# A change to a kernel

A Trainium2 kernel in raw Bass. Each change is traced through the code before it is run; then its result is given, and at the end why.

## The inputs

From the reference program:

~~~python
kernel_name = 'mk_gnn_preln_d4_gnn_r16_a83d61'
~~~

The reference program's inputs, by name, type and shape:

~~~text
x: float32 [3125, 128]
src: int32 [50000]
dst: int32 [50000]
edge_weight: float32 [50000]
L0_gnn_W0: float32 [128, 64]
L0_gnn_b0: float32 [64]
L0_gnn_W1: float32 [128, 64]
L0_gnn_b1: float32 [64]
L0_gnn_fc0: float32 [64, 1]
L0_gnn_bf0: float32 [1]
L0_gnn_fc1: float32 [64, 1]
L0_gnn_bf1: float32 [1]
L1_gnn_W_lin: float32 [128, 128]
L1_gnn_b_lin: float32 [128]
L1_gnn_W_att: float32 [256, 4]
L1_gnn_b_att: float32 [4]
L2_gnn_Wq1: float32 [128, 512]
L2_gnn_bq1: float32 [512]
L2_gnn_Wk1: float32 [128, 512]
L2_gnn_bk1: float32 [512]
L2_gnn_Wv1: float32 [128, 512]
L2_gnn_bv1: float32 [512]
L2_gnn_Ws1: float32 [128, 512]
L2_gnn_bs1: float32 [512]
L2_gnn_Wq2: float32 [512, 256]
L2_gnn_bq2: float32 [256]
L2_gnn_Wk2: float32 [512, 256]
L2_gnn_bk2: float32 [256]
L2_gnn_Wv2: float32 [512, 256]
L2_gnn_bv2: float32 [256]
L2_gnn_Ws2: float32 [512, 128]
L2_gnn_bs2: float32 [128]
L3_gnn_ln_gamma: float32 [128]
L3_gnn_ln_beta: float32 [128]
L3_gnn_W: float32 [128, 256]
L3_gnn_b: float32 [128]
~~~

## The kernel

This version passes the check below. Parts that the changes do not touch are left out, as marked.

~~~python
import concourse.bass as bass
from concourse import mybir
from contextlib import ExitStack
class Steps:
    def __init__(self, eng, sem, i, per, first=0):
        self.eng, self.sem, self.start, self.per, self.n = eng, sem, i * per + first, per, 0
    def did(self, ins):
        self.n += 1
        ins.then_inc(self.sem, 1)
    def link(self, ins):
        self.did(ins)
        self.eng.wait_ge(self.sem, self.start + self.n)
    def end(self):
        assert self.n == self.per, (self.n, self.per)
def gnn_stack(nc, a, out):
    f32, bf16, i32 = mybir.dt.float32, mybir.dt.bfloat16, mybir.dt.int32
    ALU, ACT, AX = mybir.AluOpType, mybir.ActivationFunctionType, mybir.AxisListType.X
    ds = bass.ds
    x_in, src_in, dst_in, w_in = a["x"], a["src"], a["dst"], a["edge_weight"]
    P, F = 128, 128
    N, E = x_in.shape[0], src_in.shape[0]
    NB = -(-N // P)
    NFULL = N // P
    NREST = N - NFULL * P
    NP = NB * P
    J = 400
    EP = E // J
    HU = 8
    QU = 4
    S4 = 4
    U = S4 * HU
    G = -(-(E // P + NB) // U)
    T = G * U
    TQ = T // 4
    TP = T + 1 + (P * J - E) // P
# ... lines 36 to 39 left out
    NG = J // HU
    NS = 5
    JQ = J // 4
    assert EP * J == E and CH * CB == NB and NG % NS == 0 and NG % 2 == 0 and G * U >= (E + NB * (P - 1)) // P
    ctx = ExitStack()
    with ctx:
        def sb(name, shape, dt=f32):
            return ctx.enter_context(nc.sbuf_tensor(name, shape, dt))
        def sem(name):
            return ctx.enter_context(nc.semaphore(name))
        def dram(name, shape, dt=f32):
            return nc.dram_tensor(name, shape, dt, kind="Internal").ap()
        RW = (3, 2)
        rec_dram = [dram("rec_by_src", [P * TP, RW[0]]), dram("rec_by_dst", [P * TP, RW[1]])]
        loT_dram = [dram("loT_src", [J, P], bf16), dram("loT_dst", [J, P], bf16)]
        relT_dram = [dram("relT_by_src", [T, P], bf16), dram("relT_by_dst", [T, P], bf16)]
        dloT_dram = dram("dloT_by_src", [T, P], bf16)
        pos_dram = dram("softmax_by_position", [T * P, 8])
        t_v0 = dram("t_v0", [NP, F])
        t_v1 = dram("t_v1", [NP, 65])
        t_xl = dram("t_xl", [NP, 140])
        t_h2 = dram("t_h2", [NP, F])
# ... lines 62 to 67 stand in the diff
        h2T = sb("h2T", [P, NP])
        rec = [sb("rec_s", [P, T, RW[0]]), sb("rec_d", [P, T, RW[1]])]
        blk = [sb("block_of_tile_s", [P, T], i32), sb("block_of_tile_d", [P, T], i32)]
        alpha = sb("alpha", [P, T, 4])
        ident = sb("ident", [P, P])
        iota_f = sb("iota_f", [P, P])
        pidx = sb("pidx", [P, 1])
        WORK = 11264
        work = sb("work", [P, WORK])
        zero_s = sb("zero_s", [P, P], bf16)
        def view(base, at, shape, dt=f32):
# ... lines 79 to 82 left out
            v = base[:, at:at + words]
# ... lines 84 to 90 left out
        def carve(at, shape, dt=f32):
            return view(work, at, shape, dt)
        accf = acc[:, :, :].rearrange("p a b -> p (a b)")
        bigf = big[:, :, :].rearrange("p a b -> p (a b)")
        ring = carve(0, [U, F])
        ring140 = carve(0, [U, 140])
        ring256 = carve(0, [U, 256])
        oh = carve(4480, [2 * HU, P])
        ohm = carve(6528, [2 * HU, P], bf16)
        ohTb = carve(7552, [2, HU * P], bf16)
        w3b = carve(8576, [T, 3], bf16)
        wrest = carve(9216, [T])
        zero_b = carve(9664, [512], bf16)
        relB = carve(10240, [2, HU * P], bf16)
        ohT = carve(8192, [2, HU * P])
        ohTq = carve(4480, [2, HU * P], bf16)
        ohw = carve(4480, [4, 512])
# ... lines 108 to 116 left out
        relw = sb("relw", [P, 2, HU, 5])
# ... lines 118 to 211 left out
        rec_s_words = rec[0][:, :, :].rearrange("p t w -> p (t w)")
# ... lines 213 to 239 left out
        s_cst = sem("constants_ready")
        s_x = sem("x_loaded")
        s_xz = sem("x_zeroed")
        s_key = sem("edges_loaded")
        s_w0 = sem("weights0_loaded")
        s_pad = sem("pads_set")
        s_filled = sem("rec_dram_filled")
        s_sc = [sem(f"scattered{k}") for k in range(NS)]
        s_cp = sem("scatter_slots_filled")
        s_scd = sem("scatter_order_done")
        s_gate = sem("pool_gate")
        s_rec = sem("rec_back")
        s_relf = sem("rel_compact")
        s_relp = sem("rel_transposed")
        s_rele = sem("rel_evac")
        s_relw = sem("rel_written")
        s_rowsB = [sem("key_rows0"), sem("key_rows1")]
# ... lines 257 to 262 stand in the diff
        s_wTe = sem("weights_transposed_copied")
        NWT = 38
        block = ctx.enter_context(nc.Block())
        NLN = 9
        VAR = 6
        NE = 15
        N1 = NLN + 3
        N2 = NLN
        N2B = 3 * CB
        N3 = 2 * NLN + 4
        DONE, at_ = {}, 0
        for stage, per in (("n0", NLN), ("l0e", 2 * NE), ("n1", N1), ("n2", N2), ("n2b", N2B), ("n3", N3), ("n4", 2)):
            DONE[stage] = at_
            at_ += CH * per
        def table_rows(t, i):
            return t[ds(i * CN, CN), :].rearrange("(b p) f -> p b f", p=P)
        made = {}
        def ph(name):
# ... lines 281 to 287 stand in the diff
        RING = {"L0h2": 0, "L1C": 1, "L2A": 2, "L2C": 3, "L2D": 4, "L2F": 5}
        CLOSED = {"L0h1": 1, "L0h2": 2, "L1C": 3, "L2F": 4, "L3": 5}
        KEPT = {"L0h1": 1, "L1C": 2, "L2C": 3}
        SCORED = {"L1": 1, "L2A": 2, "L2D": 3}
        TURNED = {"n0": 0, "n1": CH + 1, "n2": 2 * (CH + 1), "n3": 3 * (CH + 1), "n4": 4 * (CH + 1)}
        ROOTS = {"n0": 0, "n1": CH, "n2": 2 * CH, "n3": 3 * CH}
        HT = {"n0": 0, "n1": CH, "n2": 2 * CH, "n3": 3 * CH, "n4": 4 * CH}
        MM = {"n0": 0, "n1": CH + 1, "n3": 2 * CH + 1, "n4": 3 * CH + 1}
        STORED = {"n0": 0, "n2": CH + 1, "n2b": 2 * CH + 2, "n3": 3 * CH + 3}
# ... lines 297 to 302 stand in the diff
            return EARLIER.get(name, 0) * G * S4 + half_no(i, h)
        def sig(name, what):
            return ph(SHARED.get(name, name) + what)
        def credit(eng, name, what, n):
            if name not in EARLIER:
                eng.sem_inc(sig(name, what), n)
        def gathered(name, i):
            return (rounds[name] * G + i + 1) * HU * 16
        def rel_count(name, i, h):
            return (rel_rounds[name] * G * 2 + i * 2 + h // 2 + 1) * 16
        def loaded_blocks(engine, o, i, h):
            return [b for c in (0, QU) for b in nc.values_load_multi_w_load_instructions(
                blk[o][0:1, ds(i * U + h * HU + c, QU)], engines=[engine], min_val=0, max_val=NB - 1,
                skip_runtime_bounds_check_because="the sort counts block ends and takes the minimum with NB - 1")[1]]
        def tiles_of(i, h):
            return ds(i * U + h * HU, HU)
        def each_half(eng, half):
            with eng.Fori(0, G) as i:
                for h in range(S4):
                    half(i, h)
        def ahead(eng, first, then):
            first(0, 0)
            with eng.Fori(0, G - 1) as i:
                for h in range(S4):
                    first(*((i, h + 1) if h < S4 - 1 else (i + 1, 0)))
                    then(i, h)
            for h in range(S4):
                if h < S4 - 1:
                    first(G - 1, h + 1)
                then(G - 1, h)
        def bases_of(i, s):
            return before_tile[:, :, ds(i * 2 * HU + s * HU, HU)].rearrange("p b k -> p k b")
        @block.sync
        def _(sp):
# ... lines 337 to 345 left out
            def key_rows(o):
                sp.wait_ge(ph("keyT_written"), 16 * o + 16)
                with sp.Fori(0, NG // 2) as i:
                    for s in (0, 1):
                        sp.wait_ge(ph("key_rows_used"), o * NG + i * 2 + s + 1)
                        at = ds(i * 2 * HU + s * HU, HU)
                        sp.dma_start(loB[:, s, :], loT_dram[o][at, :].rearrange("t e -> (t e)").partition_broadcast(P)).then_inc(s_rowsB[s], 16)
# ... lines 353 to 358 left out
            for n, nm in enumerate(("b0", "b1", "fc0", "fc1")):
                v = a["L0_gnn_" + nm]
                v = v if n < 2 else v.rearrange("a b -> (a b)")
                sp.dma_start(brow[:, n // 2, (n % 2) * 64:(n % 2) * 64 + 64], v.partition_broadcast(P)).then_inc(s_w0, 16)
            for n in (0, 1):
                sp.dma_start(bf_b[:, n:n + 1], a[f"L0_gnn_bf{n}"].partition_broadcast(P)).then_inc(s_w0, 16)
# ... lines 365 to 390 left out
            def records_back(o):
                sp.wait_ge(s_scd, o + 1)
                sp.dma_start(rec[o][:, :, :].rearrange("p t w -> p (t w)"),
                             rec_dram[o].rearrange("(p t) w -> p (t w)", p=P)[:, 0:T * RW[o]]).then_inc(s_rec, 16)
            def rel_rows_out(o):
                sp.wait_ge(s_rele, 2 if o == 0 else 3)
                sp.dma_start(relT_dram[o].rearrange("(q r) e -> r q e", q=4), relTs[0:TQ, :, :]).then_inc(s_relw, 16)
                if o == 0:
                    sp.dma_start(dloT_dram.rearrange("(q r) e -> r q e", q=4), dloTs[0:TQ, :, :]).then_inc(s_relw, 16)
            def rel_rows(name, o):
                used = ph("rel_used")
                if name == "L1":
                    sp.sem_inc(used, 2)
                with sp.Fori(0, G) as i:
                    for h in range(S4):
                        sp.wait_ge(used, rel_rounds[name] * G * S4 + half_no(i, h) + 1)
                        rows_h = relT_dram[o][tiles_of(i, h), :].rearrange("t e -> (t e)")
                        sp.dma_start(relB[:, h % 2, :], rows_h.partition_broadcast(P)).then_inc(s_relB[h % 2], 16)
                        if name == "L1":
                            dlo_h = dloT_dram[tiles_of(i, h), :].rearrange("t e -> (t e)")
                            sp.dma_start(dloB[:, h % 2, :], dlo_h.partition_broadcast(P)).then_inc(s_dloB[h % 2], 16)
            def node_table(name, table, tile):
                with sp.Fori(0, CH) as i:
# ... lines 414 to 419 left out
            sp.wait_ge(ph("kept"), KEPT["L0h1"])
# ... lines 421 to 424 left out
            rel_rows("L1", 0)
            records_back(1)
            sp.wait_ge(ph("scored"), SCORED["L1"])
            sp.dma_start(pos_dram.rearrange("(r x) f -> r (x f)", x=XR), shown[0:TQ, :, :].rearrange("p x f -> p (x f)")).then_inc(ph("pos_written"), 16)
            rel_rows_out(1)
            sp.wait_ge(ph("node_values"), NB * 16)
            sp.dma_start(t_xl.rearrange("(b p) f -> p b f", p=P)[:, :, F:F + 12], node1[:, :, 0:12]).then_inc(ph("xl_table"), 16)
            sp.wait_ge(s_relw, 48)
            rel_rows("L1C", 1)
            sp.wait_ge(ph("kept"), KEPT["L1C"])
            for i in range(CH):
                sp.wait_ge(ph("node_filled"), FILLED["n2"] + i + 1)
                sp.dma_start(table_rows(t_h2, i), hs2[i % 2]).then_inc(ph("n2_table"), 16)
# ... lines 438 to 449 stand in the diff
                sp.dma_start(table_rows(t_v2, i), kv[:, :, 256:512]).then_inc(ph("n2b_table"), 16)
                sp.wait_ge(ph("n2b_table"), i * 32 + 32)
                sp.sem_inc(ph("node_stored"), 1)
            sp.wait_ge(ph("stage_free"), FREE["n2b"])
            rel_rows("L2D", 1)
            node_table("n3", t_h3, vs)
            sp.wait_ge(ph("final"), 1)
            sp.dma_start(out[0:NFULL * P, :].rearrange("(b p) f -> p b f", p=P), x[:, 0:NFULL, :]).then_inc(s_out, 16)
# ... lines 458 to 460 left out
        def _(pool):
            nc.gpsimd.memset(ident[:, :], 0.0).then_inc(s_cst, 1)
            nc.gpsimd.memset(lower, 1.0).then_inc(s_cst, 1)
            nc.gpsimd.iota(iota_f[:, :], [[1, P]], base=0, channel_multiplier=0, allow_small_or_imprecise_dtypes=True).then_inc(s_cst, 1)
            nc.gpsimd.iota(pidx[:, :], [[0, 1]], base=0, channel_multiplier=1, allow_small_or_imprecise_dtypes=True).then_inc(s_cst, 1)
            nc.gpsimd.iota(bval, [[1, 26]], base=0, channel_multiplier=0, allow_small_or_imprecise_dtypes=True).then_inc(s_cst, 1)
            nc.gpsimd.iota(iotaT, [[1, T]], base=0, channel_multiplier=0, allow_small_or_imprecise_dtypes=True).then_inc(s_cst, 1)
            nc.gpsimd.iota(padb, [[3, J]], base=T * P - EP, channel_multiplier=1, allow_small_or_imprecise_dtypes=True).then_inc(s_cst, 1)
# ... lines 469 to 474 left out
            def gate(s, n):
                pool.wait_ge(s, n)
                pool.sem_inc(s_gate, 1)
            def scatter(o):
                def slots(i, h, free):
                    if free:
                        pool.wait_ge(s_sc[h], (o * (NG // NS) + i) * HU * 16)
                        pool.sem_inc(s_gate, 1)
                    pool.wait_ge(ph("rows_ready"), o * NG + i * NS + h + 1)
                    pool.sem_inc(s_gate, 1)
                    j = i * NS * HU + h * HU
                    at = slice(h * HU, (h + 1) * HU)
                    nc.gpsimd.tensor_copy(sc_idx[:, at], rowI[o][:, ds(j, HU)]).then_inc(s_cp, 1)
                    nc.gpsimd.tensor_copy(sc_rec[o][:, at, :], recE[o][:, ds(j, HU), :]).then_inc(s_cp, 1)
# ... lines 489 to 493 left out
                def group(i, h, nxt, free):
                    gate(s_cp, (o * NG + i * NS + h) * 2 + 2)
                    send(h, range(0, QU))
                    if nxt:
                        slots(*nxt, free)
                    send(h, range(QU, HU))
                last = NG // NS - 1
# ... lines 501 to 503 left out
                with pool.Fori(1, last) as i:
# ... lines 505 to 508 left out
                for h in range(NS):
                    gate(s_sc[h], (o + 1) * (NG // NS) * HU * 16)
                pool.sem_inc(s_scd, 1)
            def gathers(name, o, table, width, landing):
                r = rounds[name]
                if name in RING and RING[name] == 0:
                    pool.sem_inc(ph("ring_free"), S4)
                def slots(i, h, again):
                    if again:
                        pool.wait_ge(s_gath[h], (r * G + i) * HU * 16)
                        pool.sem_inc(s_gate, 1)
                    nc.gpsimd.tensor_copy(idx_slot[:, h * HU:(h + 1) * HU],
                                          rec[o][:, tiles_of(i, h), 0].bitcast(i32)).then_inc(ph("indices"), 1)
                def fetch(h, ks):
                    for k in ks:
                        nc.gpsimd.indirect_dma_start(
                            landing[:, h * HU + k, 0:width], None, table,
                            bass.IndirectOffsetOnAxis(ap=idx_slot[:, h * HU + k:h * HU + k + 1], axis=0)).then_inc(s_gath[h], 16)
                def half(i, h, nxt, again):
# ... lines 528 to 533 stand in the diff
                    if nxt:
                        slots(*nxt, again)
                    fetch(h, range(QU, HU))
                slots(0, 0, r > 0)
                for h in range(S4):
                    half(0, h, (0, h + 1) if h < S4 - 1 else (1, 0), r > 0 or h == S4 - 1)
                with pool.Fori(1, G - 1) as i:
                    for h in range(S4):
                        half(i, h, (i, h + 1) if h < S4 - 1 else (i + 1, 0), True)
                for h in range(S4):
                    half(G - 1, h, (G - 1, h + 1) if h < S4 - 1 else None, True)
            gate(s_filled, 32)
            scatter(0)
            gate(s_rec, 16)
            gate(ph("n0_table"), CH * 16)
            gate(ph("rows_ready"), 2 * NG)
            gathers("L0h1", 0, t_v0, 128, ring)
            gate(ph("v1_table"), 16)
            gathers("L0h2", 0, t_v1, 65, ring)
            scatter(1)
            gate(ph("pos_written"), 16)
            for b in range(NB):
                nc.gpsimd.indirect_dma_start(
                    node1[:, b, 4:12], None, pos_dram,
                    bass.IndirectOffsetOnAxis(ap=node_pos[:, b:b + 1], axis=0)).then_inc(ph("node_values"), 16)
            gate(ph("xl_table"), 32)
            gathers("L1C", 1, t_xl, 140, ring140)
# ... lines 561 to 568 stand in the diff
            gate(ph("scored"), SCORED["L2D"])
            gathers("L2F", 1, t_v2, 256, ring256)
            gate(ph("n3_table"), 16 * CH)
            gate(ph("stage_free"), FREE["n3"])
            gathers("L3", 1, t_h3, F, ring)
        @block.vector
        def _(dve):
            V = nc.vector
            flow = Steps(dve, ph("flow"), 0, 0)
            link = flow.link
            def bc(v, n):
                return v.unsqueeze(len(v.shape)).to_broadcast(list(v.shape) + [n])
# ... lines 581 to 605 left out
            def high_one_hots(o, i, s):
                return V.tensor_tensor(ohhi[:, s, :].rearrange("p (k b) -> p k b", b=NB),
                                       bc(hiF[o][:, ds(i * 2 * HU + s * HU, HU)], NB),
                                       bval[:, 0:NB].unsqueeze(1).to_broadcast([P, HU, NB]), ALU.is_equal)
            def count_tiles(o):
                with dve.Fori(0, NG // 2) as i:
                    for s in (0, 1):
                        dve.wait_ge(ph("counted"), o * NG + i * 2 + s + 1)
# ... lines 614 to 628 left out
                dve.wait_ge(ph("counts_kept"), (o + 1) * NG + 2)
# ... lines 630 to 640 left out
            def rows_of_edges(o):
                def low(i, s):
                    g = o * NG + i * 2 + s
                    dve.wait_ge(s_rowsB[s], (o * (NG // 2) + i + 1) * 16)
                    dve.wait_ge(ph("found"), g + 1)
                    V.tensor_scalar(ohTl[:, s, :], loB[:, s, :], pidx[:, 0:1], None, ALU.is_equal).then_inc(ph("key_rows_used"), 1)
# ... lines 647 to 652 left out
                def mask(i, s):
                    g = o * NG + i * 2 + s
                    dve.wait_ge(ph("compared"), g + 1)
                    V.tensor_tensor(earlier[:, s, :].rearrange("p (k e) -> p k e", e=P), psf[:, s * 1024:s * 1024 + HU * P].rearrange("p (k e) -> p k e", e=P),
                                    lower.unsqueeze(1).to_broadcast([P, HU, P]), ALU.mult).then_inc(ph("masked"), 1)
                def then(i, s):
# ... lines 659 to 673 left out
                    V.scalar_tensor_tensor(rowI[o][:, ds(i * 2 * HU + s * HU, HU)], low_, float(TP), high_, ALU.mult, ALU.add).then_inc(ph("rows_ready"), 1)
# ... lines 675 to 704 left out
            def one_hots(out_t, o, i, h):
                return V.tensor_tensor(out_t, rec[o][:, tiles_of(i, h), 1:2].to_broadcast([P, HU, P]),
                                       iota_f[:, :].unsqueeze(1).to_broadcast([P, HU, P]), ALU.is_equal)
            def sweep_one_hots(name, o, weighted):
                def half(i, h):
                    dve.wait_ge(sig(name, "_product"), nth(name, i, h) + 1)
                    s = h % 2
                    at = slice(s * HU, (s + 1) * HU)
                    if weighted:
                        one_hots(ohm[:, at, :], o, i, h).then_inc(sig(name, "_plain"), 1)
                        dve.wait_ge(sig(name, "_plain"), nth(name, i, h) + 1)
                        w = rec[o][:, tiles_of(i, h), 2:3].to_broadcast([P, HU, P])
                        V.tensor_tensor(oh[:, at, :], ohm[:, at, :], w, ALU.mult).then_inc(sig(name, "_onehot"), 1)
                    else:
                        one_hots(oh[:, at, :], o, i, h).then_inc(sig(name, "_onehot"), 1)
                each_half(dve, half)
            def records(o):
                dve.wait_ge(s_rec, 16 * (o + 1))
                V.tensor_copy(blk[o][:, :], mapI[o]).then_inc(s_relf, 1)
                V.tensor_copy(relF, rec[o][:, :, 1]).then_inc(s_relf, 1)
# ... lines 725 to 732 left out
            with dve.Fori(0, CH) as i:
                s = Steps(dve, ph("node_dve"), i, NLN, DONE["n0"])
                dve.wait_ge(ph("node_turned"), TURNED["n0"] + i + 1)
                layer_norm(s, x[:, ds(i * CB, CB), :], lambda: dve.wait_ge(ph("node_root"), ROOTS["n0"] + i + 1))
# ... lines 737 to 755 left out
            dve.wait_ge(ph("closed"), CLOSED["L0h1"])
# ... lines 757 to 760 left out
            dve.wait_ge(ph("closed"), CLOSED["L0h2"])
# ... lines 762 to 803 left out
            with dve.Fori(0, CH) as i:
                s = Steps(dve, ph("node_dve"), i, N1, DONE["n1"])
                dve.wait_ge(ph("node_turned"), TURNED["n1"] + i + 1)
                layer_norm(s, x[:, ds(i * CB, CB), :], lambda: dve.wait_ge(ph("node_root"), ROOTS["n1"] + i + 1))
# ... lines 808 to 826 left out
            def rel_one_hots(name, i, h, dst):
                dve.wait_ge(s_relB[h % 2], rel_count(name, i, h))
                return V.tensor_scalar(dst, relB[:, h % 2, :], pidx[:, 0:1], None, ALU.is_equal)
            def scores_first(i, h):
                s = h % 2
                dve.wait_ge(s_dloB[s], (i * 2 + h // 2 + 1) * 16)
                dve.wait_ge(ph("L1_found"), half_no(i, h) + 1)
                V.tensor_scalar(ohTd[:, s, :], dloB[:, s, :], pidx[:, 0:1], None, ALU.is_equal)
                rel_one_hots("L1", i, h, ohTr[:, s, :]).then_inc(ph("L1_onehot"), 1)
                dve.wait_ge(ph("L1_onehot"), half_no(i, h) + 1)
                dve.sem_inc(ph("rel_used"), 1)
                hi = ohhi1[:, s, :].rearrange("p (k b) -> p k b", b=26)[:, :, 0:NB]
                V.tensor_tensor(hi, bc(dhiF[:, tiles_of(i, h)], NB),
                                bval[:, 0:NB].unsqueeze(1).to_broadcast([P, HU, NB]), ALU.is_equal).then_inc(ph("L1_high"), 1)
# ... lines 841 to 930 left out
            dve.sem_inc(ph("scored"), 1)
            records(1)
            def looked_up(name, i, h):
                v = looked[:, h % 2, :].rearrange("p (k f) -> p k f", f=4)
                dve.wait_ge(sig(name, "_looked"), half_no(i, h) + 3)
                V.tensor_reduce(v, ps[:, 7, 0:HU * 12].rearrange("p (k c f) -> p k f c", c=3, f=4), AX,
                                ALU.add).then_inc(ph(name + "_read"), 1)
                dve.wait_ge(ph(name + "_read"), half_no(i, h) + 2)
                return v
            def messages_first(i, h):
                s = h % 2
                dve.wait_ge(ph("L1C_looked"), half_no(i, h) + 1)
                rel_one_hots("L1C", i, h, ohTb[:, s, :]).then_inc(ph("rel_used"), 1)
                dve.wait_ge(ph("L1C_product"), half_no(i, h) + 1)
                one_hots(oh[:, s * HU:(s + 1) * HU, :], 1, i, h).then_inc(ph("L1C_onehot"), 1)
            def messages(i, h):
# ... lines 947 to 949 left out
                dve.wait_ge(s_gath[h], gathered("L1C", i))
# ... lines 951 to 955 left out
                dve.wait_ge(ph("L1C_exp"), half_no(i, h) + 1)
# ... lines 957 to 966 left out
            dve.wait_ge(ph("closed"), CLOSED["L1C"])
# ... lines 968 to 980 left out
            def keep_n2(i):
# ... lines 982 to 985 left out
                V.tensor_tensor(node1[:, i * CB:(i + 1) * CB, 0:4], ps[:, 7, 0:CB * 4].rearrange("p (b f) -> p b f", f=4),
                                qk_rows[:, :, F].unsqueeze(1).to_broadcast([P, CB, 4]), ALU.add).then_inc(ph("n2_evac"), 1)
# ... lines 988 to 996 left out
            def scores_l2a(i, h, nxt):
                s = h % 2
                m = half_no(i, h)
                sl = slice(s * HU, (s + 1) * HU)
                def total(k):
                    dve.wait_ge(sig("L2A", "_multiplied"), m * HU + k + 5)
                    V.tensor_reduce(aS[:, s * HU + k, 0:2], prod[:, k % 4, 0:2 * P].rearrange("p (h c) -> p h c", h=2), AX,
                                    ALU.add).then_inc(sig("L2A", "_reduced"), 1)
                dve.wait_ge(s_gath[h], gathered("L2A", i))
                for k in range(HU):
                    dve.wait_ge(sig("L2A", "_q"), m * HU + k + 1)
                    q = ps[:, k % 4, :].rearrange("p (h c) -> p h c", h=4)
                    g = ring[:, h * HU + k, :].unsqueeze(1).to_broadcast([P, 4, F])
                    dve.wait_ge(ph("L2A_summed"), m * HU + k + 1)
                    dve.wait_ge(sig("L2A", "_reduced"), m * HU + k + 1)
                    V.tensor_tensor(prod[:, k % 4, :].rearrange("p (h c) -> p h c", h=4), q, g, ALU.mult).then_inc(sig("L2A", "_multiplied"), 1)
                    if k > 0:
                        total(k - 1)
                    if k == 3 and nxt:
                        one_hots_l2a(*nxt)
                total(HU - 1)
                dve.sem_inc(ph("ring_free"), 1)
                pl = looked_up("L2A", i, h)
                dve.wait_ge(ph("L2A_summed"), m * HU + HU + 4)
                dve.wait_ge(sig("L2A", "_reduced"), m * HU + HU + 4)
                V.tensor_tensor(alpha[:, tiles_of(i, h), :], aS[:, sl, :], pl, ALU.add).then_inc(sig("L2A", "_scored"), 1)
            def one_hots_l2a(i, h):
                s = h % 2
                dve.wait_ge(sig("L2A", "_looked"), half_no(i, h) + 1)
                rel_one_hots("L2A", i, h, ohTq[:, s, :])
                rel_one_hots("L2A", i, h, ohT[:, s, :]).then_inc(ph("rel_used"), 1)
            def with_next(eng, half):
                with eng.Fori(0, G - 1) as i:
                    for h in range(S4):
                        half(i, h, (i, h + 1) if h < S4 - 1 else (i + 1, 0))
                for h in range(S4):
                    half(G - 1, h, (G - 1, h + 1) if h < S4 - 1 else None)
            one_hots_l2a(0, 0)
            with_next(dve, scores_l2a)
            dve.wait_ge(sig("L2A", "_scored"), G * S4 + 2)
# ... lines 1037 to 1054 stand in the diff
                    part = acc[:, ds(blocks[k], 1), :]
                    V.tensor_tensor(part, part, ps[:, k % 4, :].unsqueeze(1), ALU.add).then_inc(ph("L2C_added"), 1)
                for k in range(HU):
# ... lines 1058 to 1065 stand in the diff
                for k in (HU - 2, HU - 1):
                    dve.wait_ge(ph("L2C_added"), m * HU + k + 4)
# ... lines 1068 to 1075 stand in the diff
            link(V.tensor_scalar(bl2[:, 0:256], bl2[:, 0:256], ROOTD, None, ALU.mult))
            dve.sem_inc(ph("node_stored"), 1)
            for i in range(CH):
                s = Steps(dve, ph("node_dve"), i, N2B, DONE["n2b"])
                for b in range(CB):
                    dve.wait_ge(ph("n2b_mm"), (i * CB + b) + 1)
                    if b == 0:
                        dve.wait_ge(ph("node_stored"), STORED["n2b"] + i + 1)
                    pa, pb = ps[:, 6 * ((i * CB + b) % 2), :], ps[:, 6 * ((i * CB + b) % 2) + 1, :]
                    s.did(V.scalar_tensor_tensor(q2[:, ds(i * CB + b, 1), :], pa[:, 0:256].unsqueeze(1), ROOTD, bl2[:, 0:256].unsqueeze(1),
# ... lines 1086 to 1088 left out
                    V.tensor_tensor(s2[:, ds(i * CB + b, 1), :], pb[:, 256:384].unsqueeze(1), bl2[:, 768:896].unsqueeze(1),
# ... lines 1090 to 1094 left out
            def one_hots_l2d(i, h):
                dve.wait_ge(sig("L2D", "_looked"), nth("L2D", i, h) + 1)
                rel_one_hots("L2D", i, h, ohT[:, h % 2, :]).then_inc(ph("rel_used"), 1)
            def scores_l2d(i, h, nxt):
                s = h % 2
                m = nth("L2D", i, h)
                sl = slice(s * HU, (s + 1) * HU)
                def total(k):
                    dve.wait_ge(sig("L2D", "_multiplied"), m * HU + k + 5)
                    V.tensor_reduce(aS[:, s * HU + k, 0:2], ps[:, k % 4, 0:2 * P].rearrange("p (h c) -> p h c", h=2), AX,
                                    ALU.add).then_inc(sig("L2D", "_reduced"), 1)
                dve.wait_ge(s_gath[h], gathered("L2D", i))
                for k in range(HU):
                    dve.wait_ge(sig("L2D", "_q"), m * HU + k + 1)
                    q = ps[:, k % 4, 0:2 * P]
                    V.tensor_tensor(q, q, ring256[:, h * HU + k, :], ALU.mult).then_inc(sig("L2D", "_multiplied"), 1)
                    if k > 0:
                        total(k - 1)
                    if k == 3 and nxt:
                        one_hots_l2d(*nxt)
                total(HU - 1)
                dve.sem_inc(ph("ring_free"), 1)
                dve.wait_ge(sig("L2D", "_reduced"), m * HU + HU + 4)
                V.tensor_copy(alpha[:, tiles_of(i, h), 0:2], aS[:, sl, 0:2]).then_inc(sig("L2D", "_scored"), 1)
            one_hots_l2d(0, 0)
            with_next(dve, scores_l2d)
            dve.wait_ge(sig("L2D", "_scored"), 2 * G * S4 + 2)
            dve.sem_inc(ph("scored"), 1)
            softmax(2, 1, 2, False)
            dve.wait_ge(ph("sm_back"), 6)
            link(V.memset(zero_b, 0.0))
            dve.sem_inc(ph("sums_zero"), 1)
            def mix(i, h):
# ... lines 1128 to 1130 left out
                one_hots(ohv[:, s * HU:(s + 1) * HU, :], 1, i, h).then_inc(ph("L2F_onehot"), 1)
                V.tensor_copy(relw[:, s, :, 1:3], alpha[:, tiles_of(i, h), 0:2]).then_inc(ph("L2F_weights"), 1)
# ... lines 1133 to 1139 left out
                dve.sem_inc(ph("ring_free"), 1)
            each_half(dve, mix)
            dve.wait_ge(ph("closed"), CLOSED["L2F"])
# ... lines 1143 to 1172 left out
            dve.wait_ge(ph("closed"), CLOSED["L3"])
# ... lines 1174 to 1186 left out
        def _(act):
            A = nc.scalar
            act.sem_inc(ph("counts_kept"), 2)
            def keep_counts(o):
                act.wait_ge(ph("keyT_turned"), o + 1)
                A.activation(loTs[0:JQ, :, :].rearrange("p q e -> p (q e)"), ps[0:JQ, 7, :], ACT.Copy).then_inc(ph("keyT_copied"), 1)
                with act.Fori(0, NG // 2) as i:
                    for s in (0, 1):
                        act.wait_ge(ph("counted"), o * NG + i * 2 + s + 3)
                        A.activation(counts[:, :, ds(i * 2 * HU + s * HU, HU)],
                                     ps[:, 4 + s, 0:HU * NB].rearrange("p (k b) -> p b k", b=NB), ACT.Copy).then_inc(ph("counts_kept"), 1)
            def high_bases(o):
                act.wait_ge(ph("bases"), o + 1)
                with act.Fori(0, NG // 2) as i:
                    for s in (0, 1):
                        act.wait_ge(ph("found"), o * NG + i * 2 + s + 1)
# ... lines 1203 to 1253 left out
            def softmax(n, H, show, factor=1.0):
# ... lines 1255 to 1262 left out
                if not show:
                    for h in range(H):
                        act.wait_ge(ph("sm_returned"), (0, 0, 4)[n] + h + 1)
                        A.activation(alpha[:, :, h].rearrange("p (r q) -> p q r", q=4),
                                     ps[:, h, 0:T].rearrange("p (q r) -> p q r", q=4), ACT.Copy, scale=factor).then_inc(ph("sm_back"), 1)
# ... lines 1268 to 1271 left out
            def exp_l1c(i, h):
                act.wait_ge(ph("L1C_dve"), half_no(i, h) * 5 + 3)
                A.activation(pE[:, h % 2, :, 0:4], zE[:, h % 2, :, :], ACT.Exp).then_inc(ph("L1C_exp"), 1)
            each_half(act, exp_l1c)
# ... lines 1276 to 1280 left out
            def sum_heads(i, h):
                s = h % 2
                m = half_no(i, h)
                act.wait_ge(sig("L2A", "_scored"), m + 1)
                for k in range(HU):
                    act.wait_ge(sig("L2A", "_multiplied"), m * HU + k + 5)
                    for hd in (2, 3):
                        q = prod[:, k % 4, hd * P:(hd + 1) * P]
                        ins = A.activation(q, q, ACT.Copy, accum_out=aS[:, s * HU + k, hd:hd + 1])
                    ins.then_inc(ph("L2A_summed"), 1)
            act.sem_inc(sig("L2A", "_scored"), 2)
            each_half(act, sum_heads)
            softmax(1, 4, False)
            def weigh_heads(i, h):
# ... lines 1295 to 1304 stand in the diff
            each_half(act, weigh_heads)
            def keep_flags(i):
                act.wait_ge(ph("n2b_fl"), i + 1)
                A.activation(flT[0:12, i % 2, :], psf[0:12, 1024:1024 + CN], ACT.Copy).then_inc(ph("n2b_flT"), 1)
            act.wait_ge(ph("kept"), KEPT["L2C"])
            keep_flags(0)
            for i in range(CH):
                for h in range(4):
                    act.wait_ge(ph("n2b_o"), i * 4 + h + 1)
                    at = 2048 - 1024 * (h % 2)
                    A.activation(h1T[:, h, :], psf[:, at:at + CN], ACT.Relu, bias=bs1T[:, h:h + 1]).then_inc(ph("n2b_h1"), 1)
# ... lines 1316 to 1318 left out
            def scale_l2f(i, h):
                s = h % 2
                m = half_no(i, h)
                act.wait_ge(ph("L2F_weights"), m + 1)
                act.wait_ge(s_gath[h], gathered("L2F", i))
                for k in range(HU):
                    act.wait_ge(ph("L2F_taken"), m * HU + k + 1)
                    A.activation(mixed[:, k % 4, :], ring256[:, h * HU + k, 0:F], ACT.Copy,
                                 scale=relw[:, s, k, 1:2]).then_inc(ph("L2F_scaled"), 1)
            each_half(act, scale_l2f)
# ... lines 1329 to 1331 left out
            with act.Fori(0, CH) as i:
# ... lines 1333 to 1338 left out
            with act.Fori(0, CH) as i:
# ... lines 1340 to 1343 left out
        def _(pe):
            M = nc.tensor
            def count(o):
# ... lines 1347 to 1351 left out
                with pe.Fori(0, NG // 2) as i:
                    for s in (0, 1):
                        pe.wait_ge(ph("tile_keys"), o * NG + i * 2 + s + 1)
                        pe.wait_ge(ph("counts_kept"), o * NG + i * 2 + s + 1)
# ... lines 1356 to 1365 left out
            def find(o):
                def compare(i, s):
# ... lines 1368 to 1370 left out
                    for k in range(HU):
                        at = s * 1024 + k * P
# ... lines 1373 to 1398 left out
                M.matmul(ps[:, 7, 0:T], ones[0:NB, :], flagT[0:NB, :], start=True, stop=True).then_inc(ph("map_ready"), 1)
# ... lines 1400 to 1404 left out
            def sweep_sums(name, o, width, degrees=False):
# ... lines 1406 to 1409 left out
                def half(i, h):
                    blocks = loaded_blocks(mybir.EngineType.PE, o, i, h)
                    pe.wait_ge(sig(name, "_onehot"), nth(name, i, h) + 1)
                    pe.wait_ge(s_gath[h], gathered(name, i))
# ... lines 1414 to 1421 left out
                    if name in RING:
                        pe.wait_ge(product, nth(name, i, h) + 3)
                        pe.sem_inc(ph("ring_free"), 1)
# ... lines 1425 to 1461 left out
            pe.wait_ge(ph("kept"), KEPT["L0h1"])
# ... lines 1463 to 1487 left out
            for h in range(4):
                at = ps[:, 7, h * 129:(h + 1) * 129] if h < 3 else ps[:, 6, 0:129]
                M.matmul(at, wqT[:, h, :], wkT[:, h, :], start=True, stop=True)
            for h in range(4):
                at = ps[:, 5, h * 129:(h + 1) * 129] if h < 3 else ps[:, 6, 129:258]
# ... lines 1493 to 1507 left out
            def score(i, h):
# ... lines 1509 to 1513 left out
                for k in range(HU):
                    bank, at = 2 * s + k // 4, (k % 4) * 104
# ... lines 1516 to 1522 left out
            def softmax(n, H, show):
# ... lines 1524 to 1533 left out
                M.transpose(ps[0:H, 5, P:P + TQ], keyR[0:TQ, XR - 1:XR].to_broadcast([TQ, H]), ident[0:TQ, 0:TQ]).then_inc(ph("sm_ends_turned"), 1)
# ... lines 1535 to 1548 left out
            def look_up(name, i, h, blocks, one_hots):
                pe.wait_ge(ph("rel_used"), rel_rounds[name] * G * S4 + half_no(i, h) + 3)
                pe.wait_ge(ph(name + "_read"), half_no(i, h) + 1)
# ... lines 1552 to 1562 left out
            for what in ("_product", "_looked"):
                pe.sem_inc(ph("L1C" + what), 2)
# ... lines 1565 to 1568 left out
            def sums_c(i, h):
# ... lines 1570 to 1578 left out
                pe.sem_inc(ph("ring_free"), 1)
            ahead(pe, look_c, sums_c)
            open_sums(7, False).then_inc(ph("closed"), 1)
            pe.wait_ge(ph("kept"), KEPT["L1C"])
# ... lines 1583 to 1598 left out
            pe.sem_inc(sig("L2A", "_looked"), 2)
            pe.sem_inc(ph("L2A_summed"), 4)
            pe.sem_inc(sig("L2A", "_multiplied"), 4)
            pe.sem_inc(sig("L2A", "_reduced"), 4)
            def queries_l2a(i, h):
                s = h % 2
                m = half_no(i, h)
                blocks = blocks_of(1, i, h)
                pe.wait_ge(ph("rel_used"), rel_rounds["L2A"] * G * S4 + m + 3)
                for k in range(HU):
                    pe.wait_ge(sig("L2A", "_multiplied"), m * HU + k + 1)
                    M.matmul(ps[:, k % 4, :].unsqueeze(1), ohT[:, s, k * P:(k + 1) * P], big[:, ds(blocks[k], 1), :],
                             start=True, stop=True).then_inc(sig("L2A", "_q"), 1)
                look_up("L2A", i, h, blocks, ohTq)
            each_half(pe, queries_l2a)
            softmax(1, 4, False)
            pe.sem_inc(ph("L2C_product"), 4)
            pe.sem_inc(ph("L2C_added"), 4)
# ... lines 1617 to 1624 stand in the diff
                    M.matmul(ps[:, k % 4, :], ring[:, h * HU + k, :], ohw[:, k % 4, :], start=True, stop=True).then_inc(ph("L2C_product"), 1)
                pe.wait_ge(ph("L2C_product"), m * HU + HU + 4)
                pe.sem_inc(ph("ring_free"), 1)
            each_half(pe, values_l2c)
            def turn_flags(i):
                for b in range(CB):
                    last = M.transpose(psf[0:12, 1024 + b * P:1024 + (b + 1) * P], flags[:, i * CB + b, :], ident[:, :])
                last.then_inc(ph("n2b_fl"), 1)
            pe.wait_ge(ph("flags_ready"), 1)
            pe.wait_ge(ph("kept"), KEPT["L2C"])
# ... lines 1635 to 1659 left out
            def queries_l2d(i, h):
                s = h % 2
                m = nth("L2D", i, h)
                blocks = blocks_of(1, i, h)
                pe.wait_ge(ph("rel_used"), rel_rounds["L2D"] * G * S4 + half_no(i, h) + 3)
                for k in range(HU):
                    pe.wait_ge(sig("L2D", "_reduced"), m * HU + k + 1)
                    last = M.matmul(ps[:, k % 4, 0:256].unsqueeze(1), ohT[:, s, k * P:(k + 1) * P], q2[:, ds(blocks[k], 1), :],
                                    start=True, stop=True)
                    last.then_inc(sig("L2D", "_q"), 1)
                pe.wait_ge(sig("L2D", "_q"), m * HU + HU)
                pe.sem_inc(sig("L2D", "_looked"), 1)
# ... lines 1672 to 1674 left out
            pe.wait_ge(ph("sm_back"), 6)
# ... lines 1676 to 1718 left out
~~~

## The check

Each version is built for the chip and then run in the instruction-level simulator with its race detector on. The run must end, and the outputs must be finite and agree with the reference within bounds. A version can fail by a data race, a semaphore race, a deadlock, NaN or inf, wrong values, a read of memory that it has not written, or a refusal by the build. The simulator fills memory that was never written with NaN and refuses most reads of bytes that still belong to an earlier tile.

## Change 1, to the kernel above

~~~diff
--- before.py
+++ after.py
@@ -62,6 +62,7 @@
         t_k2 = dram("t_k2", [NP, 256])
         t_v2 = dram("t_v2", [NP, 256])
         t_h3 = dram("t_h3", [NP, F])
+        rows_h2 = dram("rows_of_h2_by_position", [P, T * F])
         x = sb("x_nodes", [P, NB, F])
         acc = sb("acc", [P, NB, 512])
         big = sb("big", [P, NB, 512])
@@ -257,6 +258,8 @@
         s_relB = [sem("rel_rows0"), sem("rel_rows1")]
         s_dloB = [sem("dlo_rows0"), sem("dlo_rows1")]
         s_gath = [sem(f"gathered{k}") for k in range(S4)]
+        s_copied = [sem(f"rows_copied{k}") for k in range(S4)]
+        s_load = [sem(f"rows_loaded{k}") for k in range(S4)]
         s_out = sem("out_written")
         s_wt = sem("weights_loaded")
         s_wT = sem("weights_transposed")
@@ -281,7 +284,7 @@
             if name not in made:
                 made[name] = sem(name)
             return made[name]
-        rounds = {n: r for r, n in enumerate(("L0h1", "L0h2", "L1C", "L2A", "L2C", "L2D", "L2F", "L3"))}
+        rounds = {n: r for r, n in enumerate(("L0h1", "L0h2", "L1C", "L2A", "L2D", "L2F", "L3"))}
         rel_rounds = {n: r for r, n in enumerate(("L1", "L1C", "L2A", "L2D"))}
         EARLIER = {"L0h2": 1, "L3": 2, "L2D": 1}
         SHARED = {"L0h1": "sum", "L0h2": "sum", "L3": "sum", "L2A": "dot", "L2D": "dot"}
@@ -297,6 +300,7 @@
         FILLED = {"n2": 0, "n2b": CH, "n3": 2 * CH}
         FREE = {"n2": 1, "n2b": 2, "n3": 3}
         ROOTD = float(F) ** -0.5
+        HALF_ACC = NB * 256
         def half_no(i, h):
             return i * S4 + h
         def nth(name, i, h):
@@ -438,12 +442,40 @@
                 sp.wait_ge(ph("n2_table"), i * 16 + 16)
                 sp.sem_inc(ph("node_stored"), 1)
             sp.wait_ge(ph("stage_free"), FREE["n2"])
-            rel_rows("L2A", 1)
+            def rel_row_l2a(i, h):
+                sp.wait_ge(ph("rel_used"), rel_rounds["L2A"] * G * S4 + half_no(i, h) + 1)
+                rows_h = relT_dram[1][tiles_of(i, h), :].rearrange("t e -> (t e)")
+                sp.dma_start(relB[:, h % 2, :], rows_h.partition_broadcast(P)).then_inc(s_relB[h % 2], 16)
+            def rows_out(i, h):
+                sp.wait_ge(s_gath[h], gathered("L2A", i))
+                sp.dma_start(rows_h2[:, ds((i * U + h * HU) * F, HU * F)].rearrange("p (k f) -> p k f", f=F),
+                             ring[:, h * HU:(h + 1) * HU, :]).then_inc(s_copied[h], 16)
+            def rows_in(i, h):
+                sp.wait_ge(ph("ring_free"), RING["L2C"] * G * S4 + half_no(i, h) + 1)
+                sp.dma_start(ring[:, h * HU:(h + 1) * HU, :],
+                             rows_h2[:, ds((i * U + h * HU) * F, HU * F)].rearrange("p (k f) -> p k f", f=F)).then_inc(s_load[h], 16)
+            for h in range(S4):
+                rel_row_l2a(0, h)
+                if h >= 2:
+                    rows_out(0, h - 2)
+            with sp.Fori(1, G) as i:
+                for h in range(S4):
+                    rel_row_l2a(i, h)
+                    rows_out(*((i, h - 2) if h >= 2 else (i - 1, h + 2)))
+            for h in (2, 3):
+                rows_out(G - 1, h)
+            for h in range(S4):
+                sp.wait_ge(s_copied[h], G * 16)
+            for h in range(S4):
+                rows_in(0, h)
             sp.wait_ge(ph("scored"), SCORED["L2A"])
             for n, (c, nm) in enumerate(((0, "q"), (256, "k"), (512, "v"), (768, "s"))):
                 w = 128 if nm == "s" else 256
                 sp.dma_start(wl2[:, :, c:c + w], a[f"L2_gnn_W{nm}2"].rearrange("(h p) f -> p h f", p=P)).then_inc(ph("wl2"), 16)
                 sp.dma_start(bl2[:, c:c + w], a[f"L2_gnn_b{nm}2"].partition_broadcast(P)).then_inc(ph("wl2"), 16)
+            with sp.Fori(1, G) as i:
+                for h in range(S4):
+                    rows_in(i, h)
             with sp.Fori(0, CH) as i:
                 sp.wait_ge(ph("node_filled"), FILLED["n2b"] + i + 1)
                 sp.dma_start(table_rows(t_k2, i), kv[:, :, 0:256]).then_inc(ph("n2b_table"), 16)
@@ -528,6 +560,8 @@
                     gate(ph("indices"), r * G * S4 + half_no(i, h) + 1)
                     if name in RING:
                         gate(ph("ring_free"), RING[name] * G * S4 + half_no(i, h) + 1)
+                        if name == "L2A" and not (isinstance(i, int) and i == 0):
+                            gate(s_copied[h], i * 16)
                     elif not (isinstance(i, int) and i == 0):
                         gate(sig(name, "_product"), nth(name, i, h) - S4 + 3)
                     fetch(h, range(0, QU))
@@ -561,8 +595,38 @@
             gate(ph("n2_table"), 16 * CH)
             gate(ph("stage_free"), FREE["n2"])
             gathers("L2A", 1, t_h2, F, ring)
-            gate(ph("scored"), SCORED["L2A"])
-            gathers("L2C", 1, t_h2, F, ring)
+            pool.wait_ge(ph("sm_back"), 4)
+            nc.gpsimd.memset(accf[:, 0:HALF_ACC], 0.0).then_inc(ph("L2C_zeroed"), 1)
+            def tile_weights(i, h):
+                s = h % 2
+                nc.gpsimd.tensor_copy(relw[:, s, :, 0:1], rec[1][:, tiles_of(i, h), 1:2]).then_inc(ph("L2C_weights"), 1)
+                nc.gpsimd.tensor_copy(relw[:, s, :, 1:5], alpha[:, tiles_of(i, h), :]).then_inc(ph("L2C_weights"), 1)
+            def plain_one_hots(i, h, c):
+                at = (h % 2) * HU + c * QU
+                nc.gpsimd.tensor_tensor(ohm[:, at:at + QU, :],
+                                        rec[1][:, ds(i * U + h * HU + c * QU, QU), 1:2].to_broadcast([P, QU, P]),
+                                        iota_f[:, :].unsqueeze(1).to_broadcast([P, QU, P]), ALU.is_equal).then_inc(ph("L2C_plain"), 1)
+            def last_head(i, h, nxt):
+                s = h % 2
+                m = half_no(i, h)
+                pool.wait_ge(ph("L2C_weights"), m * 2 + 2)
+                for k in range(HU):
+                    pool.wait_ge(ph("L2C_product"), m * HU + k + 1)
+                    nc.gpsimd.tensor_scalar(ohw[:, k % 4, 3 * P:4 * P], iota_f[:, :], relw[:, s, k, 0:1],
+                                            relw[:, s, k, 4:5], ALU.is_equal, ALU.mult).then_inc(ph("L2C_helped"), 1)
+                    if k == 3 and nxt:
+                        tile_weights(*nxt)
+                        plain_one_hots(*nxt, 0)
+                    if k == 5 and nxt:
+                        plain_one_hots(*nxt, 1)
+            tile_weights(0, 0)
+            for c in (0, 1):
+                plain_one_hots(0, 0, c)
+            with pool.Fori(0, G - 1) as i:
+                for h in range(S4):
+                    last_head(i, h, (i, h + 1) if h < S4 - 1 else (i + 1, 0))
+            for h in range(S4):
+                last_head(G - 1, h, (G - 1, h + 1) if h < S4 - 1 else None)
             gate(ph("n2b_table"), 32 * CH)
             gate(ph("stage_free"), FREE["n2b"])
             gathers("L2D", 1, t_k2, 256, ring256)
@@ -1037,18 +1101,11 @@
             dve.sem_inc(ph("scored"), 1)
             softmax(1, 1, 4, False)
             dve.wait_ge(ph("sm_back"), 4)
-            link(V.memset(accf, 0.0))
-            def weighted_one_hots(i, h):
+            link(V.memset(accf[:, HALF_ACC:2 * HALF_ACC], 0.0))
+            def values_l2c(i, h):
                 s = h % 2
                 m = half_no(i, h)
-                st_ = Steps(dve, ph("L2C_weights"), 0, 0)
-                st_.start = m * 2
-                st_.link(V.tensor_copy(relw[:, s, :, 0:1], rec[1][:, tiles_of(i, h), 1:2]))
-                st_.link(V.tensor_copy(relw[:, s, :, 1:5], alpha[:, tiles_of(i, h), :]))
-                one_hots(ohm[:, s * HU:(s + 1) * HU, :], 1, i, h).then_inc(ph("L2C_plain"), 1)
-            def values_l2c(i, h, nxt):
-                s = h % 2
-                m = half_no(i, h)
+                dve.wait_ge(ph("L2C_weights"), m * 2 + 2)
                 blocks = loaded_blocks(mybir.EngineType.DVE, 1, i, h)
                 def add(k):
                     dve.wait_ge(ph("L2C_product"), m * HU + k + 1 + 4)
@@ -1058,8 +1115,6 @@
                     dve.wait_ge(ph("L2C_product"), m * HU + k + 1)
                     V.tensor_scalar(ohw[:, k % 4, 0:P], iota_f[:, :], relw[:, s, k, 0:1],
                                     relw[:, s, k, 1:2], ALU.is_equal, ALU.mult).then_inc(ph("L2C_onehot"), 1)
-                    if k == 3 and nxt:
-                        weighted_one_hots(*nxt)
                     if k >= 2:
                         dve.wait_ge(ph("L2C_added"), m * HU + k - 2 + 4)
                         add(k - 2)
@@ -1068,8 +1123,8 @@
                     add(k)
             link(V.tensor_scalar(flags, bc(deg[1][:, :], 12), 0.0, None, ALU.is_gt))
             dve.sem_inc(ph("flags_ready"), 1)
-            weighted_one_hots(0, 0)
-            with_next(dve, values_l2c)
+            dve.wait_ge(ph("L2C_zeroed"), 1)
+            each_half(dve, values_l2c)
             dve.wait_ge(ph("L2C_added"), G * U + 4)
             dve.sem_inc(ph("kept"), 1)
             dve.wait_ge(ph("wl2"), 128)
@@ -1295,10 +1350,11 @@
                 s = h % 2
                 m = half_no(i, h)
                 act.wait_ge(ph("L2C_weights"), m * 2 + 2)
-                act.wait_ge(ph("L2C_plain"), m + 1)
                 for k in range(HU):
+                    if k % QU == 0:
+                        act.wait_ge(ph("L2C_plain"), m * 2 + k // QU + 1)
                     act.wait_ge(ph("L2C_product"), m * HU + k + 1)
-                    for hd in range(1, 4):
+                    for hd in range(1, 3):
                         ins = A.activation(ohw[:, k % 4, hd * P:(hd + 1) * P], ohm[:, s * HU + k, :], ACT.Copy,
                                            scale=relw[:, s, k, 1 + hd:2 + hd])
                     ins.then_inc(ph("L2C_scaled"), 1)
@@ -1617,8 +1673,9 @@
             pe.wait_ge(ph("sm_back"), 4)
             def values_l2c(i, h):
                 m = half_no(i, h)
-                pe.wait_ge(s_gath[h], gathered("L2C", i))
+                pe.wait_ge(s_load[h], (i + 1) * 16)
                 for k in range(HU):
+                    pe.wait_ge(ph("L2C_helped"), m * HU + k + 1)
                     pe.wait_ge(ph("L2C_onehot"), m * HU + k + 1)
                     pe.wait_ge(ph("L2C_scaled"), m * HU + k + 1)
                     pe.wait_ge(ph("L2C_added"), m * HU + k + 1)
~~~

### Trace

1. The hunks, in order.
   - DRAM `rows_h2` [P, T*F] is added.
   - Semaphores `s_copied[4]` and `s_load[4]` are added.
   - `rounds` loses "L2C", so L2D, L2F and L3 become 4, 5 and 6.
   - `HALF_ACC = NB * 256` is added.
   - sync: `rel_rows("L2A", 1)` becomes `rel_row_l2a` interleaved with `rows_out`; `rows_in` reloads `ring` for L2C, with its first four before the `scored` wait and the rest after the `wl2` loads.
   - Pool `half`: an extra gate on `s_copied[h]` for L2A.
   - Pool: the L2C gathers are removed; the memset of half of `acc`, `tile_weights`, `plain_one_hots` and `last_head` are added.
   - Vector: zeroes the other half of `acc`; `weighted_one_hots` is removed; waits on `L2C_weights` and `L2C_zeroed` are added.
   - Scalar: heads 1 and 2 only, with `L2C_plain` counted twice per half.
   - PE: waits on `s_load` and `L2C_helped`.

2. Are the gather counts still consistent without L2C? `s_gath[h]` rises by HU*16 = 128 per trip. After L2A (r = 3) each stands at 4*G*128. L2D with r = 4 waits at `slots` for (4*G)*128, which is that value, and its consumers wait for `(rounds[name] * G + i + 1) * HU * 16`. `indices` uses the same r: 4*G*S4 increments exist when L2D begins. The printed L2C user of `gathered` on PE is replaced by `s_load`. Counts agree.

3. `RING` keeps "L2C" at 3. Does `ring_free` still receive that round? PE still executes `pe.sem_inc(ph("ring_free"), 1)` per L2C half, so L2D at 4*G*S4+1 is met as before. With the S4 = 4 initial credits, a wait of base + n + 1 means that half n-4 is free. For `rows_in(0, h)` this is L2A's half (G-1, h), released by vector after `total(HU - 1)`, which waited for every multiplication.

4. Can L2A's next gather overwrite a slot while `rows_out` still reads it? For i = 1, the pool gates `s_copied[h]` at 16, set by `rows_out(0, h)`; for i = G-1 it gates (G-1)*16. Trip 0 has no copy to wait for. One copy per slot is in flight, on its own semaphore, so no partial count of another DMA can fill the wait; the Trainium skill's DMA page warns of just that sharing, and it is absent here.

5. Does the interleaving on sync deadlock? Schedule: rel(0,0), rel(0,1), rel(0,2), out(0,0), rel(0,3), out(0,1), rel(1,0), out(0,2), and so on. `rel_row` of half n is reached with outs issued through n-3. It waits `rel_used`, which with two credits needs the one-hots of half n-2. Those are made inside vector's half n-3, which needs gather n-3. Gather n-3 needs half n-7 free and out(n-7), both already possible. `rows_out` of n-2 waits gather n-2, needing half n-6 scored and out(n-6). Relation rows through n are already issued. No cycle appears. The tail issues (G-1,2) and (G-1,3), so each slot gets G copies, matching `s_copied[h] >= G * 16`.

6. Is `rows_h2` written before it is read? Each `rows_in` follows all four `G * 16` waits in sync's own order, and its slices `(i * U + h * HU) * F` are exactly the written ones; T = G*U covers every column. `rows_in(0, h)` also overwrites `ring` only after the copies have read it and vector has freed it.

7. `rows_in(0, h)` precedes `scored`, whereas the old gathers came after. Which accesses lose their order? The target is work words 0 to 4095. In L2A those hold `ring`, read by vector's multiplication and by the copies, both closed in step 6. PE's queries read `ohT` and `big`, not `ring`. `ohTq` starts at 4480. No other L2A user of those words is printed.

8. `rows_in(i, h)` for i >= 1 waits for 3*G*S4 + n + 1, that is, PE's release of half n-4, issued after `L2C_product` reaches that half's last matmul. PE waits `(i + 1) * 16` on the slot's own semaphore. The `wl2` loads ahead wait only on `scored`, set before L2C, so the sync queue cannot block PE.

9. Pool's zeroing: words 0 to NB*256-1; vector zeroes NB*256 to 2*NB*256-1. Together they make the NB*512 words of `accf`. Pool waits `sm_back` at 4, the old memset's own condition. That orders scalar and PE users; is vector itself ordered before it? Vector's `scored` and softmax work feed PE and then scalar's `sm_back` copies; its softmax body is left out, so its final instruction cannot be quoted. Before adding, vector waits `L2C_zeroed`, and its own half sits behind `link`.

10. `relw` and `ohm` have two slots. At k = 3 of half m, pool has waited `L2C_product` >= 8m+4; with 4 credits that means 8m matmuls are done, hence all of half m-1. Each of those matmuls waited on `L2C_onehot`, `L2C_scaled` and `L2C_helped`, so the three readers of the slot have finished. For m = 0 the first filling follows `sm_back`, which also orders the reads of `alpha`. The last half has `nxt` None.

11. Counts for the consumers: `L2C_weights` gets two per half; vector, scalar and pool wait 2m+2, so neither copy may be missing. `L2C_plain` is 2m+1 at k = 0 and 2m+2 at k = 4, matching c = 0 and c = 1 issued in that order; k = 0 reads `ohm` rows s*8 to s*8+3, exactly c = 0. Pool does not read `ohm` itself. Its `relw` scalars come after its wait on `L2C_weights`, which satisfies the Trainium skill's GPSIMD rule that consecutive Pool instructions are no barrier.

12. `ohw` slot k%4: vector writes columns 0:128 with weight 1:2, scalar 128:384 with 2:3 and 3:4, pool 384:512 with 4:5. Columns and heads are complete and disjoint. Pool waits product 8m+k+1, so matmul k-4 has consumed the slot. PE waits all three producers. Vector's deferred `add` follows each product, and PE's `L2C_added` wait keeps the bank free. None of these waits on a later item.

13. Operand legality: pool's new operands are all SBUF: `accf`, `relw`, `rec`, `alpha`, `ohm`, `ohw`, `iota_f`. None is PSUM. The two pointer scalars are both f32, and every access starts at partition 0. `is_equal` with `mult` is the form vector used; the Trainium skill does not say whether Pool takes it, which leaves a small residue. Ten semaphores are added; the full total cannot be formed.

14. After L2C: pool's L2D gathers into `ring256` wait for `n2b_table`, downstream of vector's `kept`, after every addition; thus all readers of `ohw` and `ohm` are finished.

15. Weighing: no printed fault was found. The riskiest new access is pool's memset of `acc` against vector's unseen softmax work, held by `pool.wait_ge(ph("sm_back"), 4)`; next is the reload of `ring` without `scored`, closed by the `ring_free` and `s_copied` waits. The forecast is that the version should pass.

Verdict before the run: it passes the check (chance of passing: 83 in 100).

### Result

The version was refused by the build.

~~~text
AssertionError: tensor_tensor on nc.gpsimd: is_equal with in0 dt.float32, in1 dt.float32 and out dt.bfloat16 has no Pool-engine datapath: with a floating-point out the Pool engine runs only pow, or add, subtract and mult on floating-point inputs (neuron-cc: NCC_IBIR766 "the Pool engine only supports pow/add/subtract/mult for float TensorTensor", or NCC_IXCG966 / NCC_IXCG083 when in0 is a 32- or 64-bit integer); use nc.vector.tensor_tensor
  line 1773, in kernel: gnn_stack(nc, args, out)
  line 492, in gnn_stack: @block.gpsimd
  line 624, in _: plain_one_hots(0, 0, c)
  line 606, in plain_one_hots: nc.gpsimd.tensor_tensor(ohm[:, at:at + QU, :],
~~~

## Trying a fix

The message refuses `tensor_tensor` on `nc.gpsimd` with `is_equal`, float32 inputs and a bfloat16 output: Pool has no such datapath. The change set this off by moving the vector engine's `one_hots` into `plain_one_hots`; step 13 doubted only the scalar form. `relw[:, s, k, 0:1]` already holds the compared value, so `tensor_scalar` against `iota_f` can write `ohm` tile by tile after a wait on `L2C_weights`, which keeps the work on Pool. A build with only that cured ran out of semaphores at `n2b_flT`: `s_copied`, `s_load`, `L2C_zeroed` and `L2C_helped` add ten. Retired ones can serve from their final counts: `s_rowsB` at NG * 16, `s_dloB` at G * 32, `s_scd` at 2, `s_cp` at 4 * NG. The copies and the loads of a slot follow each other, so they can share one.

~~~diff
--- before.py
+++ after.py
@@ -259,6 +259,6 @@
         s_dloB = [sem("dlo_rows0"), sem("dlo_rows1")]
         s_gath = [sem(f"gathered{k}") for k in range(S4)]
-        s_copied = [sem(f"rows_copied{k}") for k in range(S4)]
-        s_load = [sem(f"rows_loaded{k}") for k in range(S4)]
+        s_copied = s_rowsB + s_dloB
+        COPIED = (NG * 16, NG * 16, G * 32, G * 32)
         s_out = sem("out_written")
         s_wt = sem("weights_loaded")
@@ -454,5 +454,5 @@
                 sp.wait_ge(ph("ring_free"), RING["L2C"] * G * S4 + half_no(i, h) + 1)
                 sp.dma_start(ring[:, h * HU:(h + 1) * HU, :],
-                             rows_h2[:, ds((i * U + h * HU) * F, HU * F)].rearrange("p (k f) -> p k f", f=F)).then_inc(s_load[h], 16)
+                             rows_h2[:, ds((i * U + h * HU) * F, HU * F)].rearrange("p (k f) -> p k f", f=F)).then_inc(s_copied[h], 16)
             for h in range(S4):
                 rel_row_l2a(0, h)
@@ -466,5 +466,5 @@
                 rows_out(G - 1, h)
             for h in range(S4):
-                sp.wait_ge(s_copied[h], G * 16)
+                sp.wait_ge(s_copied[h], COPIED[h] + G * 16)
             for h in range(S4):
                 rows_in(0, h)
@@ -562,5 +562,5 @@
                         gate(ph("ring_free"), RING[name] * G * S4 + half_no(i, h) + 1)
                         if name == "L2A" and not (isinstance(i, int) and i == 0):
-                            gate(s_copied[h], i * 16)
+                            gate(s_copied[h], i * 16 + COPIED[h])
                     elif not (isinstance(i, int) and i == 0):
                         gate(sig(name, "_product"), nth(name, i, h) - S4 + 3)
@@ -597,5 +597,5 @@
             gathers("L2A", 1, t_h2, F, ring)
             pool.wait_ge(ph("sm_back"), 4)
-            nc.gpsimd.memset(accf[:, 0:HALF_ACC], 0.0).then_inc(ph("L2C_zeroed"), 1)
+            nc.gpsimd.memset(accf[:, 0:HALF_ACC], 0.0).then_inc(s_scd, 1)
             def tile_weights(i, h):
                 s = h % 2
@@ -603,8 +603,9 @@
                 nc.gpsimd.tensor_copy(relw[:, s, :, 1:5], alpha[:, tiles_of(i, h), :]).then_inc(ph("L2C_weights"), 1)
             def plain_one_hots(i, h, c):
-                at = (h % 2) * HU + c * QU
-                nc.gpsimd.tensor_tensor(ohm[:, at:at + QU, :],
-                                        rec[1][:, ds(i * U + h * HU + c * QU, QU), 1:2].to_broadcast([P, QU, P]),
-                                        iota_f[:, :].unsqueeze(1).to_broadcast([P, QU, P]), ALU.is_equal).then_inc(ph("L2C_plain"), 1)
+                s = h % 2
+                pool.wait_ge(ph("L2C_weights"), half_no(i, h) * 2 + 2)
+                for k in range(c * QU, (c + 1) * QU):
+                    nc.gpsimd.tensor_scalar(ohm[:, s * HU + k, :], iota_f[:, :], relw[:, s, k, 0:1],
+                                            None, ALU.is_equal).then_inc(ph("L2C_plain"), 1)
             def last_head(i, h, nxt):
                 s = h % 2
@@ -614,5 +615,5 @@
                     pool.wait_ge(ph("L2C_product"), m * HU + k + 1)
                     nc.gpsimd.tensor_scalar(ohw[:, k % 4, 3 * P:4 * P], iota_f[:, :], relw[:, s, k, 0:1],
-                                            relw[:, s, k, 4:5], ALU.is_equal, ALU.mult).then_inc(ph("L2C_helped"), 1)
+                                            relw[:, s, k, 4:5], ALU.is_equal, ALU.mult).then_inc(s_cp, 1)
                     if k == 3 and nxt:
                         tile_weights(*nxt)
@@ -1124,5 +1125,5 @@
             link(V.tensor_scalar(flags, bc(deg[1][:, :], 12), 0.0, None, ALU.is_gt))
             dve.sem_inc(ph("flags_ready"), 1)
-            dve.wait_ge(ph("L2C_zeroed"), 1)
+            dve.wait_ge(s_scd, 3)
             each_half(dve, values_l2c)
             dve.wait_ge(ph("L2C_added"), G * U + 4)
@@ -1353,5 +1354,5 @@
                 for k in range(HU):
                     if k % QU == 0:
-                        act.wait_ge(ph("L2C_plain"), m * 2 + k // QU + 1)
+                        act.wait_ge(ph("L2C_plain"), m * HU + k + QU)
                     act.wait_ge(ph("L2C_product"), m * HU + k + 1)
                     for hd in range(1, 3):
@@ -1674,7 +1675,7 @@
             def values_l2c(i, h):
                 m = half_no(i, h)
-                pe.wait_ge(s_load[h], (i + 1) * 16)
+                pe.wait_ge(s_copied[h], (i + 1) * 16 + COPIED[h] + G * 16)
                 for k in range(HU):
-                    pe.wait_ge(ph("L2C_helped"), m * HU + k + 1)
+                    pe.wait_ge(s_cp, m * HU + k + 1 + 4 * NG)
                     pe.wait_ge(ph("L2C_onehot"), m * HU + k + 1)
                     pe.wait_ge(ph("L2C_scaled"), m * HU + k + 1)
~~~

Pool now compares in the scalar form, and scalar waits for m * 8 + 4 and m * 8 + 8, the chunk ends. All ten added semaphores go, so the total returns to that of the passing kernel. The old rounds of the reused ones end long before L2A, and their printed waits give the bases. The new risk is a base that a left-out line makes wrong, or a race report on a reused count; ordering around Pool's half of `acc` stays unproven. Chance of passing: 70 in 100.

The patched version passed the check.

The run confirms that the build takes Pool's `tensor_scalar` with `is_equal`, alone and with `mult`, and that the reused counts hold in the simulator; the patched version was not run on a chip. The patch cures the fault and keeps the one-hots on Pool, at four instructions per chunk instead of one and without the ten added semaphores. No printed run shows the shortage at `n2b_flT`, or tests that reuse alone. Vector's `one_hots` was another place to mend.

## Why change 1 failed

The rule that decides the case comes from the message: what Pool runs depends on the instruction form together with the operation and the dtypes. A comparison that `tensor_tensor` may not make with a floating-point output is not thereby barred from `tensor_scalar`. In the kernel before the change, `weighted_one_hots` called `one_hots`, which issued the comparison as `V.tensor_tensor`; the Vector engine protected it.

On a chip. The build refuses this version, so no program exists and nothing reaches a chip.

The trace in hindsight. Step 13 went wrong. It listed Pool's operands by memory, start partition and scalar dtype, and discussed only `tensor_scalar` as an operation; the one new Pool `tensor_tensor` was never checked as one. Its "small residue" was put on `tensor_scalar` with `is_equal` and `mult`, which the patched version keeps in `last_head` and the build accepts. Step 15 carried the gap on: its list of the riskiest places names only memory accesses, and its forecast of a pass was wrong. The printed lines gave the opcode, both input dtypes and the bf16 `ohm`; the engine rule came with the message.

Step 11 holds on Pool's consecutive instructions: `last_head` waits on `L2C_weights`, and every operand there starts at partition 0 and spans all partitions, so each core reads only what it wrote. Its counts for `L2C_plain` fit the refused version; in the patched version that count rises once per tile.

Step 13's "Ten semaphores are added" is right: eight come from `s_copied` and `s_load`, and of the names made through `ph`, `L2C_zeroed` and `L2C_helped` are new. It rightly left the full total open, and the patched version adds none of the ten.

To carry over. When an elementwise instruction moves from Vector to Pool, check the operation together with its input and output dtypes against what Pool runs for that instruction form; with a floating-point output, Pool's `tensor_tensor` runs only pow, or add, subtract and mult on floating-point inputs, so a comparison there is refused, and what holds for one instruction form need not hold for another, such as `tensor_scalar`.
